# A change to a kernel

A Trainium2 kernel in raw Bass. Each change is traced through the code before it is run; then its result is given, and at the end why.

## The inputs

From the reference program:

~~~python
kernel_name = 'mk_gnn_preln_d1_gnn_r64_00b106'
_drawn_inputs = setup_inputs
def setup_inputs(seed: int=0):
    np.random.seed(seed)
    _w = jnp.asarray
    def _rec_inputs():
        import jax
        import jax.numpy as jnp
        _gk = jax.random.key(seed)
        x = -0.0003713 + 1 * jax.random.normal(jax.random.fold_in(_gk, 1), (100000, 128), jnp.float32)
        src = jax.random.randint(jax.random.fold_in(_gk, 2), (25000,), 0, 100000, jnp.int32)
        dst = jnp.minimum((100000 * jax.random.uniform(jax.random.fold_in(_gk, 3), (25000,)) ** 2.0).astype(jnp.int32), 99999)
        _o = jnp.argsort(dst, stable=True)
        src = src[_o]
        dst = dst[_o]
        return (x, src, dst)
    x, src, dst = _rec_inputs()
    def _L0_gnn_setup():
        import jax, jax.numpy as jnp
        import numpy as np
        N = 100000
        E = 15625
        D_IN = 128
        D_OUT = 128
        key = jax.random.key(seed)
        ks = jax.random.split(key, 6)
        ego_embedding = jax.random.normal(ks[0], (N, D_IN), dtype=jnp.float32)
        norm = jax.random.uniform(ks[1], (N, 1), dtype=jnp.float32)
        src = jax.random.randint(ks[2], (E,), 0, N, dtype=jnp.int32)
        dst = jax.random.randint(ks[3], (E,), 0, N, dtype=jnp.int32)
        s = 1.0 / np.sqrt(D_IN)
        W1 = jax.random.uniform(ks[4], (D_IN, D_OUT), dtype=jnp.float32, minval=-s, maxval=s)
        W2 = jax.random.uniform(ks[5], (D_IN, D_OUT), dtype=jnp.float32, minval=-s, maxval=s)
        return {'ego_embedding': ego_embedding, 'norm': norm, 'src': src, 'dst': dst, 'W1': W1, 'W2': W2}
    _L0_gnn_all = _L0_gnn_setup()
    _L0_gnn_in = {k: v for k, v in _L0_gnn_all.items() if k in ('W1', 'W2')}
    del _L0_gnn_all
    return {'x': x, 'src': src, 'dst': dst, 'L0_gnn_W1': _L0_gnn_in['W1'], 'L0_gnn_W2': _L0_gnn_in['W2']}
def setup_inputs(seed=0):
    import zlib
    import numpy as np
    out = dict(_drawn_inputs(seed))
    spreads = {}
    factors = {'L0_gnn_W2': 3.703}
    for name, (base, spread) in spreads.items():
        noise = np.random.default_rng([zlib.crc32(name.encode()), seed]).standard_normal(out[name].shape)
        drawn = base * np.exp(spread * noise) if base else spread * noise
        out[name] = jnp.asarray(drawn.astype(out[name].dtype))
    for name, factor in factors.items():
        out[name] = (out[name] * factor).astype(out[name].dtype)
    return out
~~~

## The kernel

This version passes the check below. Parts that the changes do not touch are left out, as marked.

~~~python
from contextlib import ExitStack
import numpy as np
import concourse.bass as bass
from concourse import mybir
ALU = mybir.AluOpType
ACT = mybir.ActivationFunctionType
AX = mybir.AxisListType
F32 = mybir.dt.float32
F16 = mybir.dt.float16
BF16 = mybir.dt.bfloat16
I32 = mybir.dt.int32
P = 128
D = 128
EPS = 1e-5
NORM_MIN = 1e-12
SLOPE = 0.2
TD = 16
TE = 4
TS = TD + 2 * TE
NZ = 4
NQ = TD // 4
BUFS = 4
XBUFS = 12
UN = 12
class Step:
    def __init__(self, blk, r):
        self.blk, self.r = blk, r
    def __call__(self, d=0):
        return self.blk * UN + (self.r + d)
    def buf(self, d=0, n=BUFS):
        return (self.r + d) % n
    def dma(self, d=0, per=1, n=BUFS):
        return (self.blk * (UN // n) + ((self.r + d) // n + 1)) * (16 * per)
def gnn_preln_kernel(nc, x, src, dst, W1, W2, out):
# ... lines 35 to 42 left out
    Q = G // 2
    QW = 2 * P
# ... lines 45 to 47 left out
    RW = G
    RL = E - (P - 1) * RW
    assert 0 < RL <= RW and 2 * RW + TE <= 512
    BEYOND = 1 << 17
# ... lines 52 to 55 left out
    srcd = nc.dram_tensor("src_rows", [Q, QW], F32).ap()
# ... lines 57 to 64 left out
    with ExitStack() as ctx:
        def sb(name, shape, dt=F32):
            return ctx.enter_context(nc.sbuf_tensor(name, shape, dt))
        def sem(name):
            return ctx.enter_context(nc.semaphore(name))
        def sems(name, n=BUFS):
            return [sem(f"{name}{i}") for i in range(n)]
        ident = sb("ident", [P, P])
        nident = sb("nident", [P, P])
        w1 = sb("w1", [P, D])
        w2 = sb("w2", [P, D])
        eps = sb("eps", [P, 1])
        ones = sb("ones", [1, 1])
        xin = sb("xin", [P, BUFS, TD * D])
        ybuf = sb("ybuf", [P, BUFS, TD * D])
        xo = sb("xo", [P, 2, TD * D])
        ct = sb("ct", [P, 2, 4 * D])
# ... lines 82 to 85 left out
        first = sb("first", [P, 1])
        ftab = sb("ftab", [P, 2, RW], F16)
        fcar = sb("fcar", [P, 2], F16)
        edge = sb("edge", [P, 2])
        fcarf = sb("fcarf", [P, 1])
        s4 = sb("s4", [P, Q, 2])
# ... lines 92 to 99 left out
        msg = sb("msg", [P, 2, TE * D])
        ye = sb("ye", [P, BUFS, TE * D])
        oe = sb("oe", [P, BUFS, TE, D])
        bst = sb("bst", [P, 2, TS * 3])
        mean = bst[:, :, 1::3]
        m2 = bst[:, :, 2::3]
        guard = sb("guard", [P, BUFS, TD + TE])
        spread = sb("spread", [P, 2, 2 * TE])
        bia = sb("bia", [P, 2, 2 * TE])
        ss = sb("ss", [P, BUFS, TD + TE])
        d2 = sb("d2", [P, TD + 3 * TE])
        dd = sb("dd", [P, TD + 3 * TE])
        rd = sb("rd", [P, 2, TD + 3 * TE])
        junk = sb("junk", [P, TD + TE, D], BF16)
        cjk = sb("cjk", [P, TE, RW], BF16)
        idx = sb("idx", [P, STEPS, 3, 2, 2], I32)
        idl = sb("idl", [P, Q, 2], I32)
        nd = sb("nd", [P, Q, 2])
# ... lines 118 to 123 left out
        endc = sb("endc", [Q, 7])
        flr = sb("flr", [Q, 1])
        fli = sb("fli", [1, 1], I32)
        ucol = sb("ucol", [Q, 1])
        umax = sb("umax", [1, 1])
        ufli = sb("ufli", [1, 1], I32)
        lrow = sb("lrow", [P, 2, 2 * D])
# ... lines 131 to 136 stand in the diff
        fdd = xo[:, 1, 5 * QW + 2 * RW:5 * QW + 3 * RW].bitcast(I32)
        masks = xin[:, 0, :].rearrange("p (k w) -> p k w", k=4)
        crow, crowf, cjunk, cio = (xin[:, 1, k * CW:(k + 1) * CW] for k in range(4))
        cioi = xin[:, 2, 0:CW].bitcast(I32)
        crowi = crow.bitcast(I32)
        place = xin[:, 2, CW:CW + 1].bitcast(I32)
        placek = xin[:, 2, CW + 1:CW + 5]
        tie = xin[:, 2, CW + 5:CW + 9]
        guardi = xin[0:1, 2, CW + 9:CW + 10].bitcast(I32)
        thr, dcf, cacc, rank = (xin[:, 2, 3 * P * 2 + k * G:3 * P * 2 + (k + 1) * G] for k in range(4))
        ecol = xin[:, 3, 0:3 * G].bitcast(I32).rearrange("p (g c) -> p g c", c=3)
        estage = xin[:, 3, 3 * G:3 * G + 6].bitcast(I32).rearrange("p (b c) -> p b c", b=2)
        pt = ctx.enter_context(nc.psum_tensor("pt", [P, 2, 512], F32))
        pu = ctx.enter_context(nc.psum_tensor("pu", [P, 2, 512], F32))
        pe_s = ctx.enter_context(nc.psum_tensor("pe_s", [P, 512], F32))
        pe_d = ctx.enter_context(nc.psum_tensor("pe_d", [P, 512], F32))
        acc = ctx.enter_context(nc.psum_tensor("acc", [P, 512], F32))
        pe_x = ctx.enter_context(nc.psum_tensor("pe_x", [P, 512], F32))
        pe_m = pe_s
        sums = acc[:, 0:BUFS * (TD + TE)].rearrange("p (b t) -> p b t", b=BUFS)
        turned = [pt[:, 0, :], pt[:, 1, :], pu[:, 0, :], pu[:, 1, :], pe_s[:]]
        s_filled = sem("s_filled")
        s_nat = sem("s_nat")
        s_w = sem("s_w")
# ... lines 161 to 166 left out
        s_carryrow = sem("s_carryrow")
        s_late = sem("s_late")
        s_ends = sem("s_ends")
        s_carry = sem("s_carry")
        s_firstc = sem("s_firstc")
        s_firsts = sem("s_firsts")
        s_totalrow = sem("s_totalrow")
        s_totals = sem("s_totals")
        s_natf = sem("s_natf")
        s_turn = sem("s_turn")
        s_idx = sem("s_idx")
        s_nfd = sem("s_nfd")
        s_fd = sem("s_fd")
# ... lines 180 to 185 stand in the diff
        u_begin = sem("u_begin")
        u_iota = sem("u_iota")
        u_pad = sem("u_pad")
        u_cols = sem("u_cols")
        u_guard = sem("u_guard")
        u_row = sem("u_row")
# ... lines 192 to 197 left out
        x_loaded = sems("x_loaded")
        x_loaded2 = sems("x_loaded2_")
# ... lines 200 to 206 left out
        dg_chain = sem("dg_chain")
        dg_done = sem("dg_done")
# ... lines 209 to 213 left out
        bn_done = sem("bn_done")
# ... lines 215 to 224 left out
        t_done = sem("t_done")
        t_evac = sem("t_evac")
        m_done = sem("m_done")
# ... lines 228 to 239 left out
        def steps(eng, do, last):
# ... lines 241 to 245 left out
            for i in range(LOOPS * UN, last + 1):
                do(Step(LOOPS, i - LOOPS * UN), i)
        def has(i, d):
            return i is None or 0 <= i + d < STEPS
        def whole(n):
            return [(0, n // 16 * 16), (n // 16 * 16, n)] if n % 16 else [(0, n)]
        def chunk(t, s, i, d):
            if i is not None and i + d == STEPS - 1:
                return t[(STEPS - 1) * CH:N, :].rearrange("(p t) f -> p (t f)", t=TD), whole(LASTP)
            return t[bass.ds(s(d) * CH, CH), :].rearrange("(p t) f -> p (t f)", t=TD), whole(P)
# ... lines 256 to 259 left out
        def _(sp):
            sp.dma_start(w1[:], W1).then_inc(s_w, 16)
            sp.dma_start(w2[:], W2).then_inc(s_w, 16)
            sp.wait_ge(s_filled, 1)
            flat = lambda t, a, b, q: t[a:b].rearrange("(q w) -> q w", q=q)
            for row, shift in ((0, 0), (2, 1), (3, None)):
                rows_of = flat(src, 0, QF * QW, QF) if shift is None else flat(dst, shift, QF * QW + shift, QF)
                for lo, hi in whole(QF):
                    sp.dma_start(nat[lo:hi, row, :], rows_of[lo:hi]).then_inc(s_nat, 16)
            sp.dma_start(nat[1:QF, 1, :], flat(dst, QW - 1, QF * QW - 1, QF - 1)).then_inc(s_nat, 16)
            sp.dma_start(nat[0:1, 1, 1:QW], flat(dst, 0, QW - 1, 1)).then_inc(s_nat, 16)
            sp.dma_start(nat[QF:Q, 0, 0:QR], flat(dst, QF * QW, E, 1)).then_inc(s_nat, 16)
            sp.dma_start(nat[QF:Q, 1, 0:QR + 1], flat(dst, QF * QW - 1, E, 1)).then_inc(s_nat, 16)
            sp.dma_start(nat[QF:Q, 2, 0:QR - 1], flat(dst, QF * QW + 1, E, 1)).then_inc(s_nat, 16)
            sp.dma_start(nat[QF:Q, 3, 0:QR], flat(src, QF * QW, E, 1)).then_inc(s_nat, 16)
            for a, at in ((0, 0), (1, 1)):
                for lo, hi in ((0, 112), (112, P - 1)):
                    sp.dma_start(fdp[at + lo:at + hi, a, :], flat(dst, lo * RW, hi * RW, hi - lo)).then_inc(s_fd, 16)
            sp.dma_start(fdp[P - 1:P, 0, 0:RL], flat(dst, (P - 1) * RW, E, 1)).then_inc(s_fd, 16)
            sp.dma_start(fdp[0:1, 1, 0:RL], flat(dst, (P - 1) * RW, E, 1)).then_inc(s_fd, 16)
# ... lines 280 to 285 stand in the diff
            def load_srow(s, d):
                sp.dma_start(
                    srow[:, s.buf(d), :],
                    src_flat[bass.ds(s(d) * (TE * P), TE * P)].rearrange("(o w) -> o w", o=1).to_broadcast([P, TE * P]),
                ).then_inc(srow_loaded[s.buf(d)], 16)
            for i in range(3):
                load_srow(Step(0, 0), i)
            sp.wait_ge(s_late, 1)
            sp.dma_start(flagd, fli[:]).then_inc(s_flag, 16)
            def do(s, i):
# ... lines 296 to 306 stand in the diff
                    ).then_inc(same_loaded[s.buf()], 16)
                if has(i, 3):
                    if has(i, -1):
                        sp.wait_ge(ge_done, s())
                    load_srow(s, 3)
                if has(i, -4):
                    sp.wait_ge(f_done, s(-3))
                    dst_rows, parts = chunk(out, s, i, -4)
                    for lo, hi in parts:
                        sp.dma_start(dst_rows[lo:hi], xo[lo:hi, s.buf(-4, 2), :]).then_inc(out_stored[s.buf(-4)], 16)
                    sp.dma_start(lated[bass.ds(s(-4) * (2 * P), 2 * P), :].rearrange("(h p) w -> p h w", h=2),
                                 oe[:, s.buf(-4), :, :].rearrange("p (h t) f -> p h (t f)", h=2)
                                 ).then_inc(late_stored[s.buf(-4)], 16)
            steps(sp, do, STEPS + 3)
            for b in range(BUFS):
                n = len(range(b, STEPS, BUFS))
                sp.wait_ge(out_stored[b], 16 * n + (more(STEPS - 1, 0) if b == (STEPS - 1) % BUFS else 0))
                sp.wait_ge(late_stored[b], 16 * n)
        @block.gpsimd
        def _(pool):
            pool.memset(ident[:], 0.0).then_inc(s_zero, 1)
# ... lines 328 to 330 left out
            pool.affine_select(out=ident[:], in_=ident[:], compare_op=ALU.not_equal, fill=1.0, base=0,
# ... lines 332 to 334 left out
            with pool.If(unsorted > 0):
                pool.wait_ge(u_begin, 1)
                for a, row in enumerate((0, 3)):
# ... lines 338 to 351 left out
                def load_chunk(c):
                    pool.dma_start(crowi, padded[0, bass.ds(c * CW, CW)].rearrange("(o w) -> o w", o=1)
                                   .to_broadcast([P, CW])).then_inc(u_row, 16)
# ... lines 355 to 385 left out
                pool.wait_ge(s_fd, 16 * 6)
# ... lines 387 to 391 left out
            pool.wait_ge(s_idx, 1)
# ... lines 393 to 454 left out
            with pool.If(late > 0):
                def bring(q, b):
                    pool.tensor_copy(lstage[:, b, :], idl[:, bass.ds(q, 1), :].rearrange("p o h -> p (o h)")
                                     ).then_inc(lstaged, 1)
                    pool.dma_start(lrow[:, b, :], lated[bass.ds(q * P, P), :]).then_inc(late_got[b], 16)
                def put(q, b, times, first=False, last=False):
                    pool.wait_ge(late_got[b], times * 16 + 16)
                    if not first:
# ... lines 463 to 466 left out
                    for h in range(2):
                        scatter(lrow[:, b, h * D:(h + 1) * D], lstage[:, b, h:h + 1], late_put)
                bring(0, 0)
                put(0, 0, 0, first=True)
                with pool.Fori(0, Q // 2 - 1) as half:
                    put(half * 2 + 1, 1, half)
                    put(half * 2 + 2, 0, half + 1)
# ... lines 474 to 477 left out
        def _(dve):
            link = [0]
            def chain(ins):
                link[0] += 1
                ins.then_inc(s_ch, 1)
                dve.wait_ge(s_ch, link[0])
            dve.memset(fdp[:, 0, :], BEYOND)
            dve.memset(fdp[:, 1, :], BEYOND)
# ... lines 486 to 492 stand in the diff
            dve.memset(guard[:], NORM_MIN * NORM_MIN)
            dve.memset(d2[:], 1.0)
            dve.memset(spread[:], 1.0 / D)
            dve.wait_ge(s_iota, 1)
            dve.tensor_scalar(ioq, iotai[0:Q, :], 1.0, None, ALU.add)
            chain(dve.tensor_scalar(rowi[:, 1:2], rowi[:, 0:1], 1, None, ALU.logical_shift_right))
            dve.tensor_scalar(lim[:], rowi[:, 1:2], float(CH), float(CH - 1), ALU.mult, ALU.add)
            dve.wait_ge(s_ident, 1)
            dve.tensor_scalar(nident[:], ident[:], -1.0, None, ALU.mult).then_inc(s_const, 1)
            dve.wait_ge(s_nat, 16 * (6 + 3 * len(whole(QF))))
            dve.scalar_tensor_tensor(flf, nat[:, 1, :], 0.0, nat[:, 0, :], ALU.add, ALU.is_gt, accum_out=ucol[:]
                                     ).then_inc(s_unsorted, 1)
            def local(chain):
                dve.tensor_copy(natf[:, 0, :], nat[:, 3, :])
                chain(dve.tensor_copy(df, nat[:, 0, :]))
                dve.tensor_scalar(natf[:, 1, :], df, float(N - 1), None, ALU.min)
                chain(dve.tensor_tensor(nf, nat[:, 0, :], nat[:, 1, :], ALU.is_equal))
                dve.tensor_tensor(nl, nat[:, 0, :], nat[:, 2, :], ALU.is_equal)
                dve.tensor_copy(nf16[:], nf)
                chain(dve.tensor_tensor_scan(cloc, nf, onesq, 0.0, ALU.mult, ALU.add))
                dve.tensor_copy(endc[:, 0:1], cloc[:, QW - 1:QW])
                dve.tensor_copy(endc[:, 2:3], nf[:, 0:1])
                dve.scalar_tensor_tensor(endc[:, 1:2], cloc[:, QW - 1:QW], float(QW), nf[:, 0:1],
                                         ALU.is_equal, ALU.mult)
                chain(dve.tensor_tensor(fsm, cloc, ioq, ALU.is_equal))
                chain(dve.tensor_scalar(flf, df, lim[:, 0:1], None, ALU.is_gt))
                chain(dve.tensor_tensor(natf[:, 7, :], flf, nl, ALU.max))
                chain(dve.scalar_tensor_tensor(natf[:, 3, :], natf[:, 7, :], PAD, df, ALU.mult, ALU.add))
                chain(dve.tensor_scalar(natf[:, 7, :], flf, -1.0, 1.0, ALU.mult, ALU.add))
                chain(dve.tensor_tensor(flf, natf[:, 7, :], nl, ALU.max))
                chain(dve.scalar_tensor_tensor(natf[:, 4, :], flf, PAD, df, ALU.mult, ALU.add))
                chain(dve.tensor_scalar(flf, natf[:, 4, :], float(N), None, ALU.is_lt))
                chain(dve.tensor_reduce(endc[:, 4:5], flf, AX.X, ALU.max))
# ... lines 526 to 532 left out
            with dve.If(unsorted > 0):
# ... lines 534 to 542 left out
                for k in range(4):
                    last = dve.tensor_scalar(placek[:, k:k + 1], place, float(k * P), None, ALU.add)
# ... lines 545 to 549 left out
                uchain(dve.tensor_scalar(thr, dcf, 0.5, None, ALU.add))
                before = ulink[0]
                each = 1 + G + 4 + 2
                with dve.Fori(0, GP // CW) as c:
# ... lines 554 to 558 left out
                    with dve.Fori(0, G) as g:
                        dve.wait_ge(u_ch, c * each + g + (before + 1))
                        dve.tensor_scalar(cjunk, crowf, thr[:, bass.ds(g, 1)], None, ALU.is_lt, ALU.add,
                                          accum_out=cacc[:, bass.ds(g, 1)]).then_inc(u_ch, 1)
                    for k in range(4):
                        dve.wait_ge(u_ch, c * each + (before + 1 + G + k))
                        dve.scalar_tensor_tensor(cjunk, crowf, dcf[:, bass.ds(c * 4 + k, 1)], masks[:, k, :],
                                                 ALU.is_equal, ALU.mult, accum_out=tie[:, k:k + 1]).then_inc(u_ch, 1)
                    dve.wait_ge(u_ch, c * each + (before + 1 + G + 4))
                    dve.tensor_tensor(rank, rank, cacc, ALU.add).then_inc(u_ch, 1)
                    dve.wait_ge(u_ch, c * each + (before + 2 + G + 4))
                    dve.tensor_tensor(rank[:, bass.ds(c * 4, 4)], rank[:, bass.ds(c * 4, 4)], tie, ALU.add
                                      ).then_inc(u_ch, 1)
                dve.wait_ge(u_ch, GP // CW * each + before)
                dve.tensor_scalar(ecol[:, :, 0], rank, 1.0, None, ALU.add).then_inc(u_rank, 1)
                dve.wait_ge(u_rank, 1)
# ... lines 575 to 586 stand in the diff
            chain(dve.tensor_reduce(rows[0:1, 5, 0:1], pe_s[0:1, 3 * P:3 * P + Q], AX.X, ALU.max))
            dve.tensor_copy(fli[:], rows[0:1, 5, 0:1]).then_inc(s_late, 1)
# ... lines 589 to 635 stand in the diff
                if k == 0:
                    dve.wait_ge(lk_done, s(d) * 2 + (half + 1))
                one = dve.tensor_scalar(cjk[:, half * 2 + k, :], pe_x[:, k * RW:(k + 1) * RW],
                                        s4f[:, bass.ds(s(d) * TE + (half * 2 + k), 1)], None,
                                        ALU.is_equal, ALU.add, accum_out=cnt[:, half * 2 + k:half * 2 + k + 1])
                if k == 1:
                    one.then_inc(cnt_done, 1)
            def degrees(s, d):
                dve.wait_ge(cnt_done, s(d) * 2 + 2)
                dve.scalar_tensor_tensor(deg[:], cnt[:], 1.0, pe_x[:, 2 * RW:2 * RW + TE], ALU.max, ALU.add
                                         ).then_inc(dg_chain, 1)
            def norms_of(s, d):
                dve.wait_ge(dg_chain, s(d + 1))
                dve.tensor_tensor(spread[:, s.buf(d, 2), 0:TE], deg[:], ndf[:, bass.ds(s(d) * TE, TE)], ALU.mult
                                  ).then_inc(dg_done, 1)
            def edge_spread(s, d):
                dve.wait_ge(dg_done, s(d + 1))
                dve.wait_ge(edge_bn_done, s(d + 1))
                dve.scalar_tensor_tensor(d2[:, TD + TE:TD + 3 * TE], m2[:, s.buf(d, 2), TD:TS], EPS * D,
                                         spread[:, s.buf(d, 2), :], ALU.add, ALU.mult).then_inc(d2_ready, 1)
            def edge_bias(s, d):
# ... lines 657 to 672 stand in the diff
                b = s.buf(d)
                if first == 0:
                    dve.wait_ge(x_loaded[b], s.dma(d) + more(i, d))
                for t in range(first, last, 2):
                    if t == TD // 2:
                        dve.wait_ge(x_loaded2[b], s.dma(d) + more(i, d))
                    pair = row_pair(s, d, t, xin[:, b, t * D:(t + 2) * D].rearrange("p (r f) -> p f r", r=2))
                if last == TD:
                    pair.then_inc(bn_done, 1)
            def stats_edges(s, d, k):
                e = s.buf(d, XBUFS)
                at = k % 2 * 2
                if k == 0:
                    dve.wait_ge(xs_got[e], s.dma(d, TE, XBUFS))
                if k == 2:
                    dve.wait_ge(xd_got[e], s.dma(d, TE, XBUFS))
                rows_in = (xs, xd)[k // 2]
                pair = row_pair(s, d, TD + 2 * k, rows_in[:, e, at:at + 2, :].rearrange("p r f -> p f r"))
                if k == 3:
                    pair.then_inc(edge_bn_done, 1)
            def stats_guard(s, d):
                dve.wait_ge(bn_done, s(d + 1))
                dve.tensor_scalar(guard[:, s.buf(d), 0:TD], m2[:, s.buf(d, 2), 0:TD], NORM_MIN * NORM_MIN / D,
                                  EPS * NORM_MIN * NORM_MIN, ALU.mult, ALU.add)
            def out_edges(s, first, last):
                b, e = s.buf(-2), s.buf(-2, XBUFS)
                for t in range(first, last):
                    dve.scalar_tensor_tensor(oe[:, b, t, :], ye[:, b, t * D:(t + 1) * D], rd[:, s.buf(0, 2), TD + t:TD + t + 1],
                                             xd[:, e, t, :], ALU.mult, ALU.add)
            def out_dense(s, first, last):
                b = s.buf(-2)
                for t in range(first, last):
                    f = slice(t * D, (t + 1) * D)
                    dve.scalar_tensor_tensor(xo[:, s.buf(-2, 2), f], ybuf[:, b, f], rd[:, s.buf(0, 2), t:t + 1],
                                                   xin[:, b, f], ALU.mult, ALU.add)
            def leaky_quarter(s, q):
                yq = ybuf[:, s.buf(-1), q * 512:(q + 1) * 512]
# ... lines 710 to 720 stand in the diff
            edge_bias(Step(0, 0), 0)
            def do(s, i):
                if has(i, -1):
                    b, h, hp = s.buf(-1), s.buf(-1, 2), s.buf(-2, 2)
                    dve.wait_ge(et_done, s())
                    dve.wait_ge(same_loaded[b], s.dma(-1))
# ... lines 727 to 733 left out
                    dve.tensor_tensor_scan(agg[:, h, :], same[:, b, :], pe_s[:], start, ALU.mult, ALU.add
                                           ).then_inc(scan_done, 1)
                if has(i, -1):
                    dve.wait_ge(u_evac, s() * NQ)
# ... lines 738 to 740 left out
                    dve.tensor_tensor(prod[:, h, :], agg[:, h, :], hdt[:, h, :], ALU.mult).then_inc(prod_done, 1)
                if has(i, 1):
                    stats_edges(s, 1, 0)
                if has(i, 2):
                    count_one(s, 2, 0, 0)
                if has(i, -1):
                    leaky_quarter(s, 1)
                if has(i, 1):
                    stats_edges(s, 1, 1)
                if has(i, 2):
                    count_one(s, 2, 0, 1)
                if has(i, 1):
                    stats_edges(s, 1, 2)
# ... lines 754 to 766 left out
                if has(i, 1) and has(i, -1):
                    dve.wait_ge(t_done, s() * NQ)
# ... lines 769 to 807 left out
                if has(i, 1):
                    stats_guard(s, 1)
                if has(i, -2):
                    out_dense(s, 8, 9)
                if has(i, 2):
                    count_one(s, 2, 1, 0)
                if has(i, -2):
                    out_dense(s, 9, 10)
                if has(i, 2):
                    count_one(s, 2, 1, 1)
                if has(i, -2):
                    out_dense(s, 10, 11)
                if has(i, 2):
                    degrees(s, 2)
                if has(i, -2):
                    out_dense(s, 11, 12)
                if has(i, 2):
                    norms_of(s, 2)
                if has(i, -2):
                    b, f = s.buf(-2), slice((TD - NZ) * D, TD * D)
                    dve.wait_ge(z_done, s(-1))
                    dve.tensor_tensor(xo[:, s.buf(-2, 2), f], ybuf[:, b, f], xin[:, b, f], ALU.add).then_inc(f_done, 1)
                if has(i, -1):
                    mb = msg[:, s.buf(-1, 2), :]
                    dve.wait_ge(msg_done, s())
                    dve.scalar_tensor_tensor(ye[:, s.buf(-1), :], mb, SLOPE, mb, ALU.mult, ALU.max
# ... lines 834 to 836 left out
        def _(act):
            def row_signs(s, d, i=None):
                h = s.buf(d, 2)
                act.wait_ge(srow_loaded[s.buf(d)], s.dma(d))
                if i is None or i + d >= 2:
                    act.wait_ge(lk_done, s(d - 1) * 2)
# ... lines 843 to 859 stand in the diff
                def relu_rows(to, rows, scale, bias):
                    for t in range(TE):
                        last = act.activation(to[:, t, :], rows[:, t, :], ACT.Relu, bias=bias[:, t:t + 1],
                                              scale=scale[:, t:t + 1])
                    return last
                def squares(d, first, last):
                    b = s.buf(d)
                    for t in range(first, last):
                        act.activation(junk[:, t, :], ybuf[:, b, t * D:(t + 1) * D], ACT.Square,
                                       accum_out=sums[:, b, t:t + 1])
                if has(i, -1):
# ... lines 871 to 874 left out
                    act.copy(hdt[:, s.buf(-1, 2), :], pe_d[:]).then_inc(hdt_done, 1)
# ... lines 876 to 881 left out
                if has(i, -2):
                    squares(-2, 13, TD)
# ... lines 884 to 887 left out
                if has(i, 3):
                    row_signs(s, 3, i)
                if has(i, -2):
                    b = s.buf(-2)
                    act.wait_ge(ye_done, s(-1))
                    for t in range(TE):
                        last = act.activation(junk[:, TD + t, :], ye[:, b, t * D:(t + 1) * D], ACT.Square,
                                              accum_out=sums[:, b, TD + t:TD + t + 1])
# ... lines 896 to 909 left out
                act.activation(dd[:], d2[:], ACT.Sqrt).then_inc(dd_ready, 1)
# ... lines 911 to 919 left out
                if has(i, -2):
                    act.wait_ge(rd_ready, s(2))
                    for t in range(TD - NZ, TD):
                        row = ybuf[:, s.buf(-2), t * D:(t + 1) * D]
# ... lines 924 to 938 left out
        def _(pe):
            pe.wait_ge(s_const, 1)
            pe.wait_ge(s_unsorted, 1)
            pe.matmul(pe_x[0:1, 0:Q], ucol[:, 0:1], ident[0:Q, 0:Q], start=True, stop=True).then_inc(s_urow, 1)
            pe.wait_ge(s_endc, 1)
            for a, row in enumerate((0, 1, 3, 4)):
                for h in range(2):
                    last = pe.transpose(turned[a][:, h * P:h * P + Q], natf[:, row, h * P:(h + 1) * P], ident[0:Q, 0:Q])
            last.then_inc(s_turn, 1)
# ... lines 948 to 968 stand in the diff
                    pe.wait_ge(ge_done, s(d + 1))
                    if i is None or i + d > 0:
                        pe.wait_ge(dg_chain, s(d))
                if half or i is None or i + d > 0:
                    pe.wait_ge(cnt_done, s(d) * 2 + half)
                for k in range(2):
                    edges = slice((half * 2 + k) * P, (half * 2 + k + 1) * P)
                    for part in range(2):
                        last = pe.matmul(pe_x[:, k * RW:(k + 1) * RW], ge[:, h, 0, edges], ftab[:, part, :],
                                         start=part == 0, stop=part == 1)
                if half:
                    for k in range(TE):
                        for sign in range(2):
# ... lines 982 to 1002 stand in the diff
                        pe.wait_ge(u_evac, s() * NQ + (q - 1))
                    for t in range(4):
                        f = slice(t * D, (t + 1) * D)
# ... lines 1006 to 1021 stand in the diff
                    pe.wait_ge(prod_done, s())
                    for t in range(TE):
                        f = slice(t * D, (t + 1) * D)
                        pe.matmul(pe_m[:, f], hdt[:, h, f], w1[:], start=True, stop=False)
                        pe.matmul(pe_m[:, f], agg[:, h, f], w1[:], start=False, stop=False)
                        last = pe.matmul(pe_m[:, f], prod[:, h, f], w2[:], start=False, stop=True)
                    last.then_inc(em_done, 1)
                if has(i, 2):
                    lookup(s, 2, 1)
                if has(i, 0):
# ... lines 1032 to 1038 left out
                    for t in range(TE):
                        f = slice(t * D, (t + 1) * D)
                        pe.transpose(pe_s[:, f], hs[:, h, t, :], ident[:])
                        last = pe.transpose(pe_d[:, f], hd[:, h, t, :], ident[:])
# ... lines 1043 to 1057 left out
~~~

## The check

Each version is built for the chip and then run in the instruction-level simulator with its race detector on. The run must end, and the outputs must be finite and agree with the reference within bounds. A version can fail by a data race, a semaphore race, a deadlock, NaN or inf, wrong values, a read of memory that it has not written, or a refusal by the build. The simulator fills memory that was never written with NaN and refuses most reads of bytes that still belong to an earlier tile.

## Change 1, to the kernel above

~~~diff
--- before.py
+++ after.py
@@ -131,6 +131,7 @@
         nat = xo[0:Q, 1, 0:5 * QW].bitcast(I32).rearrange("q (a w) -> q a w", a=5)
         natf = xo[0:Q, 0, :].rearrange("q (a w) -> q a w", a=8)
         df, nf, nl, cloc, fsm, flf, onesq, ioq = (ye[0:Q, k // 2, k % 2 * QW:(k % 2 + 1) * QW] for k in range(8))
+        lsm = df
         rows = ybuf[0:1, 0, 0:9 * P].rearrange("o (r p) -> o r p", r=9)
         iotai = oe[:, 0, :, :].rearrange("p t f -> p (t f)")[:, 0:QW].bitcast(I32)
         fdp = xo[:, 1, 5 * QW:5 * QW + 2 * RW].bitcast(I32).rearrange("p (a w) -> p a w", a=2)
@@ -180,6 +181,8 @@
         s_ftab = sem("s_ftab")
         s_first = sem("s_first")
         s_flag = sem("s_flag")
+        s_s4 = sem("s_s4")
+        s_eps = sem("s_eps")
         s_unsorted = sem("s_unsorted")
         s_urow = sem("s_urow")
         s_uflag = sem("s_uflag")
@@ -280,6 +283,13 @@
             sp.wait_ge(s_endc, 1)
             sp.dma_start(nfd, nf16[:]).then_inc(s_nfd, 16)
             sp.dma_start(srcd, natf[:, 0, :]).then_inc(s_nfd, 16)
+            def load_x(s, i):
+                src_rows, parts = chunk(x, s, i, 0)
+                for half, loaded in enumerate((x_loaded, x_loaded2)):
+                    f = slice(half * TD * D // 2, (half + 1) * TD * D // 2)
+                    for lo, hi in parts:
+                        sp.dma_start(xin[lo:hi, s.buf(), f], src_rows[lo:hi, f]).then_inc(loaded[s.buf()], 16)
+            load_x(Step(0, 0), 0)
             sp.wait_ge(s_nfd, 32)
             same_flat = nfd.rearrange("q w -> (q w)")
             src_flat = srcd.rearrange("q w -> (q w)")
@@ -296,11 +306,8 @@
                 if has(i, 0):
                     if has(i, -4):
                         sp.wait_ge(f_done, s(-3))
-                    src_rows, parts = chunk(x, s, i, 0)
-                    for half, loaded in enumerate((x_loaded, x_loaded2)):
-                        f = slice(half * TD * D // 2, (half + 1) * TD * D // 2)
-                        for lo, hi in parts:
-                            sp.dma_start(xin[lo:hi, s.buf(), f], src_rows[lo:hi, f]).then_inc(loaded[s.buf()], 16)
+                    if i != 0:
+                        load_x(s, i)
                     sp.dma_start(
                         same[:, s.buf(), :],
                         same_flat[bass.ds(s() * (TE * P), TE * P)].rearrange("(o w) -> o w", o=1).to_broadcast([P, TE * P]),
@@ -486,7 +493,7 @@
             dve.memset(nat[:, 0, :], int(PAD))
             dve.memset(nat[:, 1:3, :], -1)
             dve.memset(nat[:, 3, :], 0).then_inc(s_filled, 1)
-            dve.memset(eps[:], EPS)
+            dve.memset(eps[:], EPS).then_inc(s_eps, 1)
             dve.memset(ones[:], 1.0)
             dve.memset(rows, 0.0)
             dve.memset(onesq, 1.0)
@@ -575,12 +582,27 @@
                 dve.wait_ge(u_back, 112)
                 local(lambda ins: uchain(ins, GP // CW * each))
             dve.tensor_copy(endc[:, 3:4], endc[:, 0:1]).then_inc(s_endc, 1)
+            dve.wait_ge(s_fd, 16 * 6)
+            chain(dve.tensor_scalar(fdp[:], fdp[:], BEYOND, None, ALU.min))
+            chain(dve.tensor_copy(first[:], fdp[:, 0, 0:1]))
+            chain(dve.memset(first[0:1, :], -1.0))
+            dve.tensor_scalar(edge[:, 0:1], first[:], -1.0, 0.5, ALU.mult, ALU.add)
+            dve.tensor_scalar(edge[:, 1:2], first[:], -1.0, -0.5, ALU.mult, ALU.add).then_inc(s_first, 1)
+            chain(dve.tensor_scalar(cjk[:, 0, :], fdp[:, 1, :], first[:, 0:1], None, ALU.is_equal, ALU.add, accum_out=fcarf[:]))
             dve.wait_ge(s_turn, 1)
             for a in range(3):
                 for h in range(2):
                     last = dve.tensor_copy(idx[:, :, a, :, h],
                                            turned[a][:, h * P:h * P + Q].rearrange("p (b q) -> p b q", q=2))
             last.then_inc(s_idx, 1)
+            dve.tensor_scalar(fcar[:, 0:1], fcarf[:], 0.5, None, ALU.mult)
+            dve.tensor_scalar(fcar[:, 1:2], fcarf[:], -0.5, None, ALU.mult)
+            chain(dve.tensor_scalar(fdp[0:1, 1, :], fdp[0:1, 1, :], -1, None, ALU.mult))
+            chain(dve.tensor_tensor(fdd, fdp[:, 0, :], fdp[:, 1, :], ALU.subtract))
+            dve.tensor_scalar(fdp[:, 0, :], fdd, 7, None, ALU.logical_shift_right)
+            chain(dve.tensor_scalar(fdp[:, 1, :], fdd, 127, None, ALU.bitwise_and))
+            dve.tensor_scalar(ftab[:, 0, :], fdp[:, 0, :], 16.0, None, ALU.mult)
+            dve.tensor_scalar(ftab[:, 1, :], fdp[:, 1, :], 0.125, None, ALU.mult).then_inc(s_ftab, 1)
             dve.wait_ge(s_ends, 1)
             for k in range(3):
                 dve.tensor_copy(rows[0:1, k, 0:Q], pe_s[0:1, k * P:k * P + Q])
@@ -589,47 +611,18 @@
             chain(dve.tensor_tensor_scan(rows[0:1, 3, 0:Q], rows[0:1, 1, 0:Q], rows[0:1, 0, 0:Q], 0.0,
                                          ALU.mult, ALU.add))
             dve.tensor_tensor(rows[0:1, 4, 1:Q], rows[0:1, 2, 1:Q], rows[0:1, 3, 0:Q - 1], ALU.mult).then_inc(s_carryrow, 1)
+            for h in range(2):
+                dve.tensor_copy(idl[:, :, h], turned[3][:, h * P:h * P + Q])
+                last = dve.tensor_scalar(s4[:, :, h], turned[0][:, h * P:h * P + Q], 0.25, None, ALU.mult)
+            last.then_inc(s_s4, 1)
+            chain(dve.tensor_scalar(lsm, nl, -1.0, 1.0, ALU.mult, ALU.add))
             dve.wait_ge(s_carry, 1)
             chain(dve.tensor_copy(flr[:], pe_d[0:Q, 0:1]))
             chain(dve.scalar_tensor_tensor(natf[:, 7, :], fsm, flr[:, 0:1], cloc, ALU.mult, ALU.add))
-            chain(dve.tensor_scalar(fsm, nl, -1.0, 1.0, ALU.mult, ALU.add))
-            chain(dve.tensor_tensor(flf, fsm, natf[:, 7, :], ALU.mult))
+            chain(dve.tensor_tensor(flf, lsm, natf[:, 7, :], ALU.mult))
             chain(dve.tensor_tensor_scan(cloc[:, ::-1], nl[:, ::-1], flf[:, ::-1], 0.0, ALU.mult, ALU.add))
             dve.tensor_copy(endc[:, 5:6], cloc[:, 0:1])
             dve.tensor_scalar(endc[:, 6:7], cloc[:, 0:1], 0.0, None, ALU.is_equal).then_inc(s_firstc, 1)
-            chain(dve.tensor_scalar(fsm, cloc, 0.0, None, ALU.is_equal))
-            dve.wait_ge(s_firsts, 1)
-            for k in range(2):
-                last = dve.tensor_copy(rows[0:1, 6 + k, 0:Q], pe_s[0:1, k * P:k * P + Q])
-            chain(last)
-            dve.tensor_tensor_scan(rows[0:1, 8, Q - 1::-1], rows[0:1, 7, Q - 1::-1], rows[0:1, 6, Q - 1::-1], 0.0,
-                                   ALU.mult, ALU.add).then_inc(s_totalrow, 1)
-            dve.wait_ge(s_totals, 1)
-            chain(dve.tensor_copy(flr[:], pe_d[0:Q, 0:1]))
-            dve.scalar_tensor_tensor(natf[:, 7, :], fsm, flr[:, 0:1], cloc, ALU.mult, ALU.add
-                                     ).then_inc(s_natf, 1)
-            for h in range(2):
-                dve.tensor_copy(idl[:, :, h], turned[3][:, h * P:h * P + Q])
-                dve.tensor_scalar(s4[:, :, h], turned[0][:, h * P:h * P + Q], 0.25, None, ALU.mult)
-            dve.wait_ge(s_turn, 2)
-            for h in range(2):
-                last = dve.tensor_scalar(nd[:, :, h], turned[4][:, h * P:h * P + Q], 1.0 / D, None, ALU.mult)
-            last.then_inc(s_idx, 1)
-            dve.wait_ge(s_fd, 16 * 6)
-            chain(dve.tensor_scalar(fdp[:], fdp[:], BEYOND, None, ALU.min))
-            chain(dve.tensor_copy(first[:], fdp[:, 0, 0:1]))
-            chain(dve.memset(first[0:1, :], -1.0))
-            dve.tensor_scalar(edge[:, 0:1], first[:], -1.0, 0.5, ALU.mult, ALU.add)
-            dve.tensor_scalar(edge[:, 1:2], first[:], -1.0, -0.5, ALU.mult, ALU.add).then_inc(s_first, 1)
-            chain(dve.tensor_scalar(cjk[:, 0, :], fdp[:, 1, :], first[:, 0:1], None, ALU.is_equal, ALU.add, accum_out=fcarf[:]))
-            dve.tensor_scalar(fcar[:, 0:1], fcarf[:], 0.5, None, ALU.mult)
-            dve.tensor_scalar(fcar[:, 1:2], fcarf[:], -0.5, None, ALU.mult)
-            chain(dve.tensor_scalar(fdp[0:1, 1, :], fdp[0:1, 1, :], -1, None, ALU.mult))
-            chain(dve.tensor_tensor(fdd, fdp[:, 0, :], fdp[:, 1, :], ALU.subtract))
-            dve.tensor_scalar(fdp[:, 0, :], fdd, 7, None, ALU.logical_shift_right)
-            chain(dve.tensor_scalar(fdp[:, 1, :], fdd, 127, None, ALU.bitwise_and))
-            dve.tensor_scalar(ftab[:, 0, :], fdp[:, 0, :], 16.0, None, ALU.mult)
-            dve.tensor_scalar(ftab[:, 1, :], fdp[:, 1, :], 0.125, None, ALU.mult).then_inc(s_ftab, 1)
             ndf = nd[:].rearrange("p q h -> p (q h)")
             s4f = s4[:].rearrange("p q h -> p (q h)")
             def count_one(s, d, half, k):
@@ -657,16 +650,6 @@
                 dve.scalar_tensor_tensor(bia[:, s.buf(d, 2), :], mean[:, s.buf(d, 2), TD:TS], -1.0,
                                          rd[:, s.buf(d - 1, 2), TD + TE:TD + 3 * TE], ALU.mult, ALU.mult
                                          ).then_inc(affine_ready, 1)
-            for half in range(2):
-                for k in range(2):
-                    count_one(Step(0, 0), 0, half, k)
-            degrees(Step(0, 0), 0)
-            norms_of(Step(0, 0), 0)
-            for half in range(2):
-                for k in range(2):
-                    count_one(Step(0, 0), 1, half, k)
-            degrees(Step(0, 0), 1)
-            norms_of(Step(0, 0), 1)
             def row_pair(s, d, at, rows):
                 return dve.bn_stats(bst[:, s.buf(d, 2), at * 3:(at + 2) * 3], rows)
             def stats_dense(s, d, first, last, i=None):
@@ -710,11 +693,43 @@
                 done = dve.scalar_tensor_tensor(yq, yq, SLOPE, yq, ALU.mult, ALU.max)
                 if q == 3:
                     done.then_inc(y_done, 1)
-            stats_dense(Step(0, 0), 0, 0, TD, 0)
-            for k in range(4):
+            for k in range(2):
+                count_one(Step(0, 0), 0, 0, k)
+            stats_dense(Step(0, 0), 0, 0, 4, 0)
+            chain(dve.tensor_scalar(fsm, cloc, 0.0, None, ALU.is_equal))
+            dve.wait_ge(s_firsts, 1)
+            for k in range(2):
+                last = dve.tensor_copy(rows[0:1, 6 + k, 0:Q], pe_s[0:1, k * P:k * P + Q])
+            chain(last)
+            dve.tensor_tensor_scan(rows[0:1, 8, Q - 1::-1], rows[0:1, 7, Q - 1::-1], rows[0:1, 6, Q - 1::-1], 0.0,
+                                   ALU.mult, ALU.add).then_inc(s_totalrow, 1)
+            stats_dense(Step(0, 0), 0, 4, 10, 0)
+            for k in range(2):
+                count_one(Step(0, 0), 0, 1, k)
+            stats_dense(Step(0, 0), 0, 10, TD, 0)
+            degrees(Step(0, 0), 0)
+            dve.wait_ge(s_totals, 1)
+            chain(dve.tensor_copy(flr[:], pe_d[0:Q, 0:1]))
+            dve.scalar_tensor_tensor(natf[:, 7, :], fsm, flr[:, 0:1], cloc, ALU.mult, ALU.add
+                                     ).then_inc(s_natf, 1)
+            for k in range(2):
                 stats_edges(Step(0, 0), 0, k)
+            for k in range(2):
+                count_one(Step(0, 0), 1, 0, k)
+            dve.wait_ge(s_turn, 2)
+            for h in range(2):
+                last = dve.tensor_scalar(nd[:, :, h], turned[4][:, h * P:h * P + Q], 1.0 / D, None, ALU.mult)
+            last.then_inc(s_idx, 1)
+            stats_guard(Step(0, 0), 0)
+            dve.wait_ge(s_idx, 2)
+            norms_of(Step(0, 0), 0)
+            for k in range(2, 4):
+                stats_edges(Step(0, 0), 0, k)
+            for k in range(2):
+                count_one(Step(0, 0), 1, 1, k)
             edge_spread(Step(0, 0), 0)
-            stats_guard(Step(0, 0), 0)
+            degrees(Step(0, 0), 1)
+            norms_of(Step(0, 0), 1)
             dve.wait_ge(dd_ready, 1)
             dve.reciprocal(rd[:, 1, :], dd[:]).then_inc(rd_ready, 1)
             dve.wait_ge(rd_ready, 1)
@@ -843,17 +858,25 @@
                 for sign in range(2):
                     last = act.activation(ge[:, h, sign, :], srow[:, s.buf(d), :], ACT.Sign, bias=edge[:, sign:sign + 1])
                 last.then_inc(ge_done, 1)
+            def relu_quarter_of(s, i, q):
+                act.wait_ge(t_done, s() * NQ + (q + 1))
+                if q >= 2 or has(i, -1):
+                    act.wait_ge(m_done, s() * NQ + (q - 1))
+                act.activation(ct[:, q % 2, :], pt[:, q % 2, :], ACT.Relu).then_inc(t_evac, 1)
+            act.wait_ge(s_eps, 1)
+            act.activation(junk[:, 0, 0:1], eps[:], ACT.Sqrt)
             act.wait_ge(s_first, 1)
-            for d in range(3):
+            for d in range(2):
                 row_signs(Step(0, 0), d, 0)
+            for q in range(2):
+                relu_quarter_of(Step(0, 0), 0, q)
+            row_signs(Step(0, 0), 2, 0)
             act.wait_ge(d2_ready, 1)
             act.activation(dd[:], d2[:], ACT.Sqrt).then_inc(dd_ready, 1)
             def do(s, i):
                 def relu_quarter(q):
-                    act.wait_ge(t_done, s() * NQ + (q + 1))
-                    if q >= 2 or has(i, -1):
-                        act.wait_ge(m_done, s() * NQ + (q - 1))
-                    act.activation(ct[:, q % 2, :], pt[:, q % 2, :], ACT.Relu).then_inc(t_evac, 1)
+                    if i != 0 or q >= 2:
+                        relu_quarter_of(s, i, q)
                 def copy_quarter(q):
                     act.wait_ge(m_done, s() * NQ + (q + 1))
                     act.copy(ybuf[:, s.buf(), q * 512:(q + 1) * 512], pu[:, q % 2, :]).then_inc(u_evac, 1)
@@ -948,21 +971,6 @@
             for k, c in enumerate((0, 1, 2, 4)):
                 last = pe.matmul(pe_s[0:1, k * P:k * P + Q], endc[:, c:c + 1], ident[0:Q, 0:Q], start=True, stop=True)
             last.then_inc(s_ends, 1)
-            pe.wait_ge(s_carryrow, 1)
-            pe.matmul(pe_d[0:Q, 0:1], rows[0:1, 4, 0:Q], ones[0:1, 0:1], start=True, stop=True).then_inc(s_carry, 1)
-            pe.wait_ge(s_firstc, 1)
-            for k in range(2):
-                last = pe.matmul(pe_s[0:1, k * P:k * P + Q], endc[:, 5 + k:6 + k], ident[0:Q, 0:Q], start=True, stop=True)
-            last.then_inc(s_firsts, 1)
-            pe.wait_ge(s_totalrow, 1)
-            pe.matmul(pe_d[0:Q, 0:1], rows[0:1, 8, 1:Q + 1], ones[0:1, 0:1], start=True, stop=True).then_inc(s_totals, 1)
-            pe.wait_ge(s_natf, 1)
-            for h in range(2):
-                last = pe.transpose(turned[4][:, h * P:h * P + Q], natf[:, 7, h * P:(h + 1) * P], ident[0:Q, 0:Q])
-            last.then_inc(s_turn, 1)
-            pe.wait_ge(s_idx, 2)
-            pe.wait_ge(s_ftab, 1)
-            pe.wait_ge(s_w, 32)
             def lookup(s, d, half, i=None):
                 h = s.buf(d, 2)
                 if half == 0:
@@ -982,21 +990,42 @@
                             last = pe.matmul(pe_x[:, 2 * RW + k:2 * RW + k + 1], ge[:, h, sign, k * P:(k + 1) * P],
                                              fcar[:, sign:sign + 1], start=sign == 0, stop=sign == 1)
                 last.then_inc(lk_done, 1)
-            for d in range(2):
-                for half in range(2):
-                    lookup(Step(0, 0), d, half, 0)
+            def turn_quarter(s, i, q):
+                if q >= 2 or has(i, -1):
+                    pe.wait_ge(t_evac, s() * NQ + (q - 1))
+                for t in range(4):
+                    f = slice(t * D, (t + 1) * D)
+                    col = q * 4 + t
+                    pe.matmul(pt[:, q % 2, f], xin[:, s.buf(), col * D:(col + 1) * D], ident[:],
+                              is_transpose=True, start=True, stop=False)
+                    last = pe.matmul(pt[:, q % 2, f], mean[:, s.buf(0, 2), col:col + 1].to_broadcast([P, D]),
+                                     nident[:], start=False, stop=True)
+                last.then_inc(t_done, 1)
+            pe.wait_ge(s_carryrow, 1)
+            pe.matmul(pe_d[0:Q, 0:1], rows[0:1, 4, 0:Q], ones[0:1, 0:1], start=True, stop=True).then_inc(s_carry, 1)
+            pe.wait_ge(s_ftab, 1)
+            lookup(Step(0, 0), 0, 0, 0)
+            pe.wait_ge(s_firstc, 1)
+            for k in range(2):
+                last = pe.matmul(pe_s[0:1, k * P:k * P + Q], endc[:, 5 + k:6 + k], ident[0:Q, 0:Q], start=True, stop=True)
+            last.then_inc(s_firsts, 1)
+            lookup(Step(0, 0), 0, 1, 0)
+            pe.wait_ge(s_totalrow, 1)
+            pe.matmul(pe_d[0:Q, 0:1], rows[0:1, 8, 1:Q + 1], ones[0:1, 0:1], start=True, stop=True).then_inc(s_totals, 1)
+            pe.wait_ge(s_s4, 1)
+            pe.wait_ge(s_idx, 1)
+            pe.wait_ge(bn_done, 1)
+            turn_quarter(Step(0, 0), 0, 0)
+            lookup(Step(0, 0), 1, 0, 0)
+            pe.wait_ge(s_natf, 1)
+            for h in range(2):
+                last = pe.transpose(turned[4][:, h * P:h * P + Q], natf[:, 7, h * P:(h + 1) * P], ident[0:Q, 0:Q])
+            last.then_inc(s_turn, 1)
+            turn_quarter(Step(0, 0), 0, 1)
+            lookup(Step(0, 0), 1, 1, 0)
+            pe.wait_ge(s_idx, 2)
+            pe.wait_ge(s_w, 32)
             def do(s, i):
-                def turn_quarter(q):
-                    if q >= 2 or has(i, -1):
-                        pe.wait_ge(t_evac, s() * NQ + (q - 1))
-                    for t in range(4):
-                        f = slice(t * D, (t + 1) * D)
-                        col = q * 4 + t
-                        pe.matmul(pt[:, q % 2, f], xin[:, s.buf(), col * D:(col + 1) * D], ident[:],
-                                  is_transpose=True, start=True, stop=False)
-                        last = pe.matmul(pt[:, q % 2, f], mean[:, s.buf(0, 2), col:col + 1].to_broadcast([P, D]),
-                                         nident[:], start=False, stop=True)
-                    last.then_inc(t_done, 1)
                 def mul_quarter(q):
                     pe.wait_ge(t_evac, s() * NQ + (q + 1))
                     if q >= 2 or has(i, -1):
@@ -1006,16 +1035,17 @@
                         last = pe.matmul(pu[:, q % 2, f], ct[:, q % 2, f], w1[:], start=True, stop=True)
                     last.then_inc(m_done, 1)
                 if has(i, 0):
-                    pe.wait_ge(bn_done, s(1))
-                    turn_quarter(0)
-                    turn_quarter(1)
+                    if i != 0:
+                        pe.wait_ge(bn_done, s(1))
+                        turn_quarter(s, i, 0)
+                        turn_quarter(s, i, 1)
                     mul_quarter(0)
                 if has(i, 2):
                     lookup(s, 2, 0)
                 if has(i, 0):
-                    turn_quarter(2)
+                    turn_quarter(s, i, 2)
                     mul_quarter(1)
-                    turn_quarter(3)
+                    turn_quarter(s, i, 3)
                 if has(i, -1):
                     h = s.buf(-1, 2)
                     pe.wait_ge(hdt_done, s())
~~~

### Trace

1. Inventory in diff order.
   - `lsm = df`: a new name for `ye[0:Q, 0, 0:QW]`.
   - `s_s4` and `s_eps`: two new semaphores.
   - SP: `load_x` is a function, and step 0's load into `xin[:,0]` goes between `s_endc` and the `s_nfd` wait. The loop skips it by `if i != 0`.
   - DVE: the `eps` memset increments `s_eps`. The `fdp`/`first`/`fcar`/`ftab` work moves up around the `idx` copies. `idl` and `s4` move before `s_carry` and increment `s_s4`. `lsm` replaces the second use of `fsm`.
   - DVE: counts, statistics, firsts/totals and `nd` are interleaved.
   - ACT: an early Sqrt of `eps`. Step 0's quarters 0 and 1 of relu move to the prologue.
   - PE: carry, firsts, totals, natf transposes, four lookups and two turn quarters are interleaved. The `s_idx` 2 and `s_w` waits move to the end.

2. Sizes. E = 25000 gives RW = G = 196, Q = 98, QW = 256 and RL = 25000 − 127·196 = 108. `fdd` ends at 1280 + 588 = 1868, below 2048. `nat` ends at 1280, so `fdp` is clear of it.

3. Can DVE write `lsm` while `df` is still wanted? `df` is last read in `local`, whose ops are chained on DVE, and the only later reader of that slice before the loop is `tensor_tensor(flf, lsm, natf[:, 7, :])`. The RAW wait is `chain(...)` on the `lsm` op. `nl` is in `ye` buffer 1, so it is not overlaid. `fsm` now keeps the `cloc == ioq` mask until `natf[:, 7, :]` has used it; its next write, `cloc == 0`, comes after the chained scan of `cloc`. This is sound.

4. Early load into `xin[:,0]`. `masks` uses those bytes, but the printed uses stand under `If(unsorted > 0)`, before `s_endc`. `dst` is sorted by `argsort`, so the branch is not taken. Increments: `whole(128)` is one part, so `x_loaded[0]` and `x_loaded2[0]` each reach 16, which is what `s.dma(0)` asks. The loop does not load step 0 again. For a dynamic index `i` is None, so `if i != 0` loads.

5. `fdp` block moved up. `dve.wait_ge(s_fd, 16 * 6)`: 4 + 2 DMAs give 96. `first`, `fcarf` and `fdd` are each chained before their use. `fcar` is written before the `ftab` op that carries `s_ftab`. DVE's queue is strict FIFO, as the Trainium skill's page "PSUM — Partial Sum Buffer" states, and PE waits `s_ftab` before any lookup.

6. Is `turned` overwritten while DVE reads it? `turned[0]` is bank `pt[:,0]` and `turned[1]` is `pt[:,1]`. The readers are the `idx` copies (before `s_idx` = 1) and `s4` (before `s_s4`). PE runs `pe.wait_ge(s_s4, 1)` and `pe.wait_ge(s_idx, 1)` ahead of `turn_quarter(..., 0)`. `turned[3]`, which feeds `idl`, is `pu[:,1]`; its reads precede the op that increments `s_s4`, and `mul_quarter` writes `pu` only after that. The Trainium skill's PSUM page warns that two engines on one bank and quadrant collide; here each pair is fenced.

7. The `pe_s` sequence: the `s_ends` rows are read by DVE before `s_firstc`. The firsts matmuls follow `s_firstc`; DVE reads them before `s_totalrow`. The transposes into `turned[4]` = `pe_s` follow `s_natf`; DVE reads them into `nd` before `s_idx` = 2, and PE waits for that before the loop. `pe_d`: DVE's first `flr` read precedes `s_firstc`, and the totals matmul follows `s_totalrow`. Both banks hold.

8. Lookup and count handshakes on `pe_x`, by hand.
   - lookup(0,0): `ge_done` ≥ 1, gives `lk_done` 1. DVE counts k = 0, 1, giving `cnt_done` 1.
   - lookup(0,1): `cnt_done` ≥ 1, gives `lk_done` 2. DVE counts, `cnt_done` 2, then `degrees(0)`, `dg_chain` 1.
   - lookup(1,0): `ge_done` ≥ 2, `dg_chain` ≥ 1, `cnt_done` ≥ 2, gives `lk_done` 3. DVE gives `cnt_done` 3.
   - lookup(1,1): `cnt_done` ≥ 3, gives `lk_done` 4. DVE gives `cnt_done` 4, and `degrees(1)` gives `dg_chain` 2.
   - In the loop, lookup(2,0) asks `ge_done` ≥ 3, `dg_chain` ≥ 2 and `cnt_done` ≥ 4.
   The single `deg` is read by `norms_of(0)` before `degrees(1)` writes it, and `edge_spread`'s wait on `dg_done` stands between them. `cnt[0:2]` is rewritten after `degrees(0)`.

9. Is there a cycle? PE's order is carry, `s_ftab`, L00, `s_firstc`, firsts, L01, `s_totalrow`, totals, `bn_done`, T0, L10, `s_natf`, transposes, T1, L11, `s_idx` 2. DVE's order is `s_turn` 1, ftab, `s_ends`, carryrow, `s_carry`, firstc, count 00, rows 0–4, `s_firsts`, totalrow, rows 4–10, count 01, rows to 16 (`bn_done`), degrees, `s_totals`, natf, edge rows, count 10, `s_turn` 2, `nd`, count 11. Each DVE wait on PE names an item whose own waits on DVE stand earlier there. L00 needs `ge_done`, which needs `srow`, which needs `s_nfd`, incremented by SP's DMAs after `s_endc`. The pool gathers behind `xs_got` start from `s_idx` ≥ 1; their remaining waits are left out.

10. ACT: `s_eps` comes early from DVE. Signs 0 and 1 need `s_first` and `srow`. Relu 0 and 1 need `t_done` 1 and 2; T1 follows L10, which asks of ACT only `ge_done` 2. Signs 2 overwrites `ge[0]` and waits `lk_done` ≥ s(1)·2 = 2, so both readers of step 0 have finished. Then `d2_ready` comes from `edge_spread`, after count 11, which PE reaches without ACT's third signs. No cycle results.

11. Quarter counts. `t_evac` is 1 and 2 from the prologue. `mul_quarter(0)` asks ≥ 1; `turn_quarter(s, i, 2)` asks ≥ 1 and 3 asks ≥ 2. `relu_quarter` skips q < 2 only for `i == 0`. Totals per step stay at four for `t_done` and `t_evac`.

12. T0 reads `mean[:, 0, col]` while DVE writes edge statistics into the same `bst[:,0]`. The mean columns end at 15·3 + 1 = 46 and the edge writes begin at 16·3 = 48, so no byte is shared. Dense rows are final by `bn_done`, raised only where `last == TD`. The split 0–4, 4–10, 10–16 meets t = 8 in the middle part, where `x_loaded2` is awaited, so PE's read of `xin` is ordered through DVE.

13. Remaining reads. `nd` is followed by `dve.wait_ge(s_idx, 2)` before `norms_of`. `s4` precedes the chained `lsm`, so `s4f` as a scalar is settled at the first count; the Trainium skill's VectorE page warns of an unfenced same-engine scalar read, and this wait answers it. `rows` lies in `ybuf[:,0]`; ACT's copies there wait on `m_done`, which PE raises after its last read of `rows`. The Sqrt of `eps` into `junk[:, 0, 0:1]` reads written bytes, and only ACT is printed writing `junk`. `w1` is first used after `s_w` 32.

14. Weighing. No fault was met. The riskiest new access is T0 writing `pt[:,0]` where DVE had read `turned[0]`; `pe.wait_ge(s_s4, 1)` with `pe.wait_ge(s_idx, 1)` closes it. What remains is the left-out pool and setup lines. The forecast is a pass.

Verdict before the run: it passes the check (chance of passing: 88 in 100).

### Result

The version passed the check. It also gave the right result on a Trainium2 chip.

## Why change 1 passed

A near version failed with a data race:

~~~text
RaceCondition: Single-core race (core 0)
READ(nd) without proper synchronization with prior op WRITE(nd) which is DVE instruction #101, but this READ is only synchronized with DVE instructions through #96.
Prior Instruction I-2396 : DVE TensorScalarPtr wait:S[s_turn]>=2 out=[dt.float32@nd_set:[[196, 128], [2, 98]]] in=[dt.float32@pe_s_set:[[512, 128], [1, 98]], 0.0078125] op0=AluOpType.mult reverse0=False op1=AluOpType.bypass reverse1=False apply_transpose=False is_tensor_scalar_addr=False is_scalar_tensor_tensor=False is_tensor_tensor_scan=False negate_second_output=False 
[cut]
~~~

From that version to this one:

~~~diff
--- before.py
+++ after.py
@@ -722,4 +722,5 @@
             last.then_inc(s_idx, 1)
             stats_guard(Step(0, 0), 0)
+            dve.wait_ge(s_idx, 2)
             norms_of(Step(0, 0), 0)
             for k in range(2, 4):
~~~

The easiest place to break is DVE's own write and read of `nd`. Both `nd[:, :, h]` ops run after `dve.wait_ge(s_turn, 2)`; `norms_of(Step(0, 0), 0)` soon reads `ndf`, a view of `nd`. Queue order alone does not count: the message demands synchronization with "DVE instruction #101". The VectorE page of the Trainium skill likewise says the DRAIN does not make a same-engine read-after-write safe.

The second `nd` op carries `last.then_inc(s_idx, 1)`, the second increment of `s_idx`, so `dve.wait_ge(s_idx, 2)` waits for it, and through the in-order queue for both.

The near version differs only by lacking that line. Its message names the write, `S[s_turn]>=2`, output `nd_set`, factor 0.0078125 = 1/128. The reader is cut off, but is likely `norms_of`. Nothing left there covers the write: `stats_guard` waits on `bn_done` and `norms_of` on `dg_chain`, both raised by earlier DVE ops. Likely #96 is the `s_natf` op, ordered through PE's transposes and `s_turn`.

In the old kernel the `chain(...)` calls of the `fdp` block stood between the `nd` ops and the first `norms_of`; the change moved them ahead. Whether the near version goes wrong on a chip was not run.

The trace in hindsight. The forecast was right. Step 13 decided it: it names `dve.wait_ge(s_idx, 2)` between the `nd` writes and `norms_of`, the line whose absence made the near version race. Step 14 ranked T0's write to `pt[:,0]` as the riskiest access; its fence is real, but the run shows the `nd` read was the fragile one.

Recounted: RL 108, `fdd` end 1868, `cnt_done` 4 and `dg_chain` 2 before step 2's lookup, mean column 46 against edge start 48.

Step 9 left the pool's waits open, and step 14 the left-out setup lines; the passing run settles both for the check, and the chip run gave the right result.

To carry over. When a prologue is interleaved and chained ops move away from between a DVE write and a later DVE read of the same tensor, check that some wait still covers that write's own completion, as `dve.wait_ge(s_idx, 2)` does for `nd`.
